# A change to a kernel

A Trainium2 kernel in raw Bass. Each change is traced through the code before it is run; then its result is given, and at the end why.

## The inputs

The reference program's inputs, by name, type and shape:

~~~text
x: float32 [3125, 256]
src: int32 [50000]
dst: int32 [50000]
L0_gnn_W1: float32 [256, 256]
L0_gnn_att_src1: float32 [8, 32]
L0_gnn_att_dst1: float32 [8, 32]
L0_gnn_b1: float32 [256]
L0_gnn_W2: float32 [256, 256]
L0_gnn_att_src2: float32 [1, 256]
L0_gnn_att_dst2: float32 [1, 256]
L0_gnn_b2: float32 [256]
L0_mix_Wq: float32 [256, 256]
L0_mix_Wkv: float32 [512, 256]
L0_mix_Wproj: float32 [256, 256]
L0_mix_bproj: float32 [256]
L0_ffn_W_gat: float32 [256, 16]
L0_ffn_att_src: float32 [4, 4]
L0_ffn_att_dst: float32 [4, 4]
L0_ffn_b_gat: float32 [16]
L0_ffn_ln_gamma: float32 [16]
L0_ffn_ln_beta: float32 [16]
L0_ffn_W1: float32 [4, 256, 512]
L0_ffn_b1: float32 [4, 512]
L0_ffn_W2: float32 [4, 512, 256]
L0_ffn_b2: float32 [4, 256]
L0_ffn_edge_index: int32 [2, 32768]
L1_gnn_W: float32 [256, 256]
L1_gnn_att_src: float32 [8, 32]
L1_gnn_att_dst: float32 [8, 32]
L1_gnn_bias: float32 [256]
L1_gnn_gamma: float32 [256]
L1_gnn_beta: float32 [256]
L1_mix_kln_weight: float32 [8, 1, 32]
L1_mix_kln_bias: float32 [8, 1, 32]
L1_mix_vln_weight: float32 [8, 1, 32]
L1_mix_vln_bias: float32 [8, 1, 32]
L1_ffn_router_w: float32 [32, 256]
L1_ffn_router_b: float32 [32]
L1_ffn_W1: float32 [32, 256, 64]
L1_ffn_b1: float32 [32, 64]
L1_ffn_W2: float32 [32, 64, 256]
L1_ffn_b2: float32 [32, 256]
~~~

## The kernel

This version passes the check below. Parts that the changes do not touch are left out, as marked.

~~~python
from contextlib import ExitStack
import concourse.bass as bass
import numpy as np
from concourse import mybir
from concourse.alu_op_type import AluOpType as ALU
F32 = mybir.dt.float32
BF16 = mybir.dt.bfloat16
I32 = mybir.dt.int32
ACT = mybir.ActivationFunctionType
AX = mybir.AxisListType.X
P = 128
N = 3125
T = -(-N // P)
TAIL = N - (T - 1) * P
C = 256
# ... lines 16 to 20 left out
G = 8
S2 = G // 2
EARLY = 2
AHEAD = 3
NBUF = 4
EW = 19
# ... lines 27 to 32 stand in the diff
    def __init__(self, name, edges, tiles, j, c):
        self.name, self.edges, self.tiles, self.J = name, edges, tiles, j
        self.W = c + 16
# ... lines 36 to 38 left out
        assert self.Q * P >= edges + 2 * P
        self.L = j * P
MAIN = EdgeSet("m", 50000, T, 25, 256)
# ... lines 42 to 45 left out
def _passes():
    out = list(PASSES)
    for g, (es, c) in enumerate(GATS):
# ... lines 49 to 51 left out
        if g == 0:
            out += [("q", 2 * TB * 2), ("kv", T), ]
        out.append((f"h{g}", T))
        if g == 0:
            out += [("mixo", T), ("aT", T), ("proj", T)]
# ... lines 57 to 63 stand in the diff
        at += k
    return base
BASE = _passes()
# ... lines 67 to 72 left out
def build(nc, A, out):
    ctx = ExitStack()
    with ctx:
        def sb(name, shape, dt=F32):
            return ctx.enter_context(nc.sbuf_tensor(name, shape, dt))
        def dram(name, shape, dt=F32):
            return nc.dram_tensor(name, shape, dt, kind="Internal").ap()
        sems = {}
        def S(name):
            if name not in sems:
                sems[name] = ctx.enter_context(nc.semaphore(name))
            return sems[name]
        arena = sb("arena", [P, 29904])
        R1 = arena[:, 0:6800]
        R2 = arena[:, 6800:13600]
        R4 = arena[:, 13600:21200]
        R3 = arena[:, 21200:29904]
        X = sb("X", [P, T, C])
        oneh = sb("oneh", [P, 2, G, P])
        onehB = sb("onehB", [P, 2, G, P], BF16)
        onehT = sb("onehT", [P, G, P], BF16)
# ... lines 94 to 97 left out
        ones = sb("ones", [P, P])
        iota = sb("iota", [P, MAIN.Q])
# ... lines 100 to 114 left out
        seam = {e.name: sb("seam_" + e.name, [1, 4, H8, 16]) for e in (MAIN, FFN)}
        t128 = {e.name: sb("t128_" + e.name, [P, e.steps]) for e in (MAIN, FFN)}
        steps = {e.name: sb("steps_" + e.name, [65, e.steps], I32) for e in (MAIN, FFN)}
# ... lines 118 to 127 stand in the diff
        st6 = sb("st6", [P, TB, 6])
        rstd = sb("rstd", [P, T])
        epsc = sb("epsc", [P, 1])
        BD = sb("BD", [P, 2, 132])
        mask = sb("mask", [P, 132])
        b1T = sb("b1T", [P, 16])
        rwT = sb("rwT", [P, 2, EXP1])
        gates = sb("gates", [P, T, EXP0])
        dcol = sb("dcol", [P, 8])
# ... lines 137 to 141 left out
        def nodes(region):
            return region[:, 0:T * C].rearrange("p (t c) -> p t c", t=T)
        XT = R3[:, 0:2 * T * P].rearrange("p (k n) -> p k n", k=2)
# ... lines 145 to 194 left out
        wT = R3[:, 6400:8448].rearrange("p (k o m) -> p k o m", k=2, o=8)
        qT = R4[:, 0:2 * T * P].rearrange("p (k n) -> p k n", k=2)
        K0 = nodes(R1)
        V0 = R2[:, 0:T * 258].rearrange("p (t a w) -> p t a w", t=T, a=2)
        AO = nodes(R1)
        eluT = oneh[:, :, :, :].rearrange("p a b c -> p (a b c)")
        K1, V1 = nodes(R1), nodes(R4)
        W1e = R4[:, 0:4096].rearrange("p (e k f) -> p e k f", e=EXP0, k=2)
        W2e = R2[:, 0:4096].rearrange("p (e k f) -> p e k f", e=EXP0, k=4)
# ... lines 204 to 221 stand in the diff
                table[:, at(step, n)], engines=(engine,), min_val=0, max_val=last, bass_reorder=False,
                skip_runtime_bounds_check_because="the tables are clamped when they are built")[1]
        def at(start, n):
            return slice(start, start + n) if isinstance(start, int) else bass.ds(start, n)
        def bank(b):
            return PS[:, b, :]
        class Chain:
# ... lines 229 to 236 left out
            def loop(self, count, per, body, first=0):
                self.n -= first * per
                n0 = self.n
                with self.eng.Fori(first, count) as i:
                    self.i, self.K = i, per
                    body(i)
                    assert self.n - n0 == per, (self.n - n0, per)
                    self.i = None
                self.n = n0 + per * count
        def consume(eng, name, fn):
            base, n = BASE[name]
            if n == T:
                with eng.Fori(0, T // TB) as i:
                    for k in range(TB):
                        t = i * TB + k
                        eng.wait_ge(S("bank_full"), t + (base - 4))
                        fn(t, k).then_inc(S("bank_free"), 1)
            else:
                for t in range(n):
                    eng.wait_ge(S("bank_full"), t + base - 4)
                    fn(t, t % TB).then_inc(S("bank_free"), 1)
            eng.wait_ge(S("bank_free"), base + n)
        def fill(eng, name, fn):
            base, n = BASE[name]
            eng.wait_ge(S("bank_free"), base)
            for t in range(n):
                if t >= TB:
                    eng.wait_ge(S("bank_free"), t + base - 4)
                fn(t, t % TB).then_inc(S("bank_full"), 1)
        @block.sync
        def _(sp):
            def load(dst, src, name):
                sp.dma_start(dst, src).then_inc(S(name), 16)
            load(pkS, A["src"].rearrange("(p c) -> p c", p=125), "ld_edges")
            load(pkD, A["dst"].rearrange("(p c) -> p c", p=125), "ld_edges")
# ... lines 272 to 277 stand in the diff
            sp.dma_start(pk["m"][0:50000].rearrange("(p c) -> p c", p=125), pkS).then_inc(S("pkm_st"), 16)
            for e in (MAIN, FFN):
                n = e.Q * P + P - e.edges
                w = n // 16
                assert n % 16 == 0 and w <= P or e is FFN
                for o in range(0, w, P):
                    k = min(P, w - o)
                    sp.dma_start(pk[e.name][e.edges + 16 * o:e.edges + 16 * (o + k)].rearrange("(p c) -> p c", c=16),
# ... lines 286 to 295 left out
            def store_low(es, k):
# ... lines 297 to 299 left out
                sp.wait_ge(S("low_ready"), k + 1)
                sp.dma_start(v[0:(nb - 1) * P].rearrange("(b p) i -> p b i", p=P), low3[:, 0:nb - 1, :]).then_inc(S("low_st"), 16)
                sp.dma_start(v[(nb - 1) * P:es.Q], low3[0:16, nb - 1, :]).then_inc(S("low_st"), 16)
                sp.wait_ge(S("low_st"), 32 * (k + 1))
                sp.dma_start(low[es.name].rearrange("(j r i) -> j r i", r=16, i=P),
                             lowQ[es.name].rearrange("(r j i) -> j r i", r=16, i=P)).then_inc(S("low_order"), 16)
            def load_lows(g, es):
                n0 = rounds_before(g)
                def one(r, b, first):
                    if not first:
                        sp.wait_ge(S("low_used"), r + (n0 - 1))
                    sp.dma_start(lows[:, b, :], low[es.name][at(r * 2048, 2048)].unsqueeze(0).to_broadcast((P, 2048))
                                 ).then_inc(S(f"ld_low{b}"), 16)
                sp.wait_ge(S("records"), g + 1)
                sp.wait_ge(S("low_order"), 32 if g else 16)
# ... lines 315 to 320 left out
            sp.wait_ge(S("pk_st"), 48)
            sp.wait_ge(S("pkm_st"), 16)
            sp.wait_ge(S("rank_ready"), 1)
            load_prep(MAIN, 0)
            store_low(MAIN, 0)
            sp.wait_ge(S("prep_done"), 1)
# ... lines 327 to 329 left out
            def row(i, name, sem):
# ... lines 331 to 336 left out
                load(brow[:, i, 0:n], v.unsqueeze(0).to_broadcast((P, n)), sem)
# ... lines 338 to 341 left out
            for g, (es, c) in enumerate(GATS):
                if g:
                    sp.wait_ge(S("fin_done"), g)
# ... lines 345 to 350 left out
                if g == 3:
                    sp.wait_ge(S("mix1_kv"), 1)
# ... lines 353 to 364 left out
                sp.wait_ge(S("h_copied"), g + 1)
                sp.dma_start(tab[g].rearrange("(t p) w -> p t w", p=P), Hv(c)[:, :, 0:c + 8]).then_inc(S("tab_st"), 16)
                if g == 0:
                    for b in range(2):
                        sp.wait_ge(S(f"scat{b}"), 8 * SC)
                    sp.wait_ge(S("sort_room"), 1)
# ... lines 371 to 375 left out
                if g == 0:
                    for b in range(2):
                        sp.wait_ge(S(f"scat{b}"), 16 * SC)
                    sp.dma_start(pk["f"][0:FFN.edges].rearrange("(p c) -> p c", p=P),
                                 srt2.rearrange("(p c) w -> p (c w)", p=P)).then_inc(S("pk_st"), 16)
                    sp.wait_ge(S("pk_st"), 64)
                if g == 2:
                    sp.wait_ge(S("att_used"), 3)
                    row(0, "L0_ffn_ln_beta", "ld_b2")
                    sp.wait_ge(S("fin_done"), 3)
                    load(W1e[:, :, :, :].rearrange("p e k f -> p (e k) f"), A["L0_ffn_W1"].rearrange("e (k p) f -> p (e k) f", p=P), "ld_moe")
                    load(W2e[:, :, :, :].rearrange("p e k f -> p (e k) f"), A["L0_ffn_W2"].rearrange("e (k p) f -> p (e k) f", p=P), "ld_moe")
                    load(b1e, A["L0_ffn_b1"].rearrange("e (k p) -> (e k) p", p=P), "ld_moe")
                    load(b2e, A["L0_ffn_b2"].rearrange("e c -> (e c)").unsqueeze(0).to_broadcast((P, EXP0 * C)), "ld_moe")
                    sp.wait_ge(S("moe0_done"), 1)
                if g == 3:
                    sp.wait_ge(S("att_used"), 4)
                    row(0, "L1_gnn_gamma", "ld_b2")
                    row(1, "L1_gnn_beta", "ld_b2")
            sp.wait_ge(S("fin_done"), 4)
# ... lines 396 to 411 stand in the diff
            L(pool.memset(ident[:, :], 0.0))
            L(pool.affine_select(out=ident[:, :], in_=ident[:, :], compare_op=ALU.not_equal, fill=1.0,
                                 base=0, pattern=[[-1, P]], channel_multiplier=1))
            L(pool.tensor_copy(identB[:, :], ident[:, :]))
            L(pool.memset(ones[:, :], 1.0))
            L(pool.affine_select(out=ltri, in_=ones[:, :], compare_op=ALU.is_gt, fill=0.0,
                                 base=0, pattern=[[1, P]], channel_multiplier=-1))
            L(pool.affine_select(out=offd, in_=ones[:, :], compare_op=ALU.not_equal, fill=0.0,
# ... lines 420 to 431 left out
            pool.sem_inc(S("consts"), 1)
            for p in range(2):
                pool.wait_ge(S("rank_ready"), p + 1)
                dst = (srt1, srt2)[p]
                def body(i, p=p, dst=dst):
                    for b in range(2):
# ... lines 438 to 441 left out
                        pool.sem_inc(S("pool_turn"), 1)
                        for u in range(G):
                            pool.indirect_dma_start(
                                out=dst, out_offset=bass.IndirectOffsetOnAxis(ap=idx_s[:, b, u:u + 1], axis=0),
                                in_=dat_s[:, b, u:u + 1], in_offset=None).then_inc(S(f"scat{b}"), 16)
                body(0)
                L.loop(SC // 16, 4, body, first=1)
            for g, (es, c) in enumerate(GATS):
                sp_rows = rows(g)
                pool.wait_ge(S("tab_st"), 16 * (g + 1))
                def gather(b, g=g, c=c, sp_rows=sp_rows):
                    pool.sem_inc(S("pool_turn"), 1)
                    for u in range(G):
                        pool.indirect_dma_start(
                            out=sp_rows[:, b, u, 0:c + 8], out_offset=None, in_=tab[g],
                            in_offset=bass.IndirectOffsetOnAxis(ap=idx[:, b, u:u + 1], axis=0),
# ... lines 458 to 465 left out
                    gather(b)
                with pool.Fori(1, es.groups // NBUF) as i:
# ... lines 468 to 473 stand in the diff
            tt, ts, stt = v.tensor_tensor, v.tensor_scalar, v.scalar_tensor_tensor
            def tell(name, k=1):
                v.sem_inc(S(name), k)
            def scan(out_, d0, d1, init, o0, o1):
                return v.tensor_tensor_scan(out_, d0, d1, init, o0, o1)
            tell("bank_free", TB)
            tell("step_done", 4)
            tell("group_done", NBUF)
            tell("moe_free", 4)
# ... lines 483 to 488 stand in the diff
            v.wait_ge(S("ld_edges"), 32)
            L(ts(pkD, pkD, 12, None, ALU.logical_shift_left))
# ... lines 491 to 493 left out
            L(ts(srtV[0], srtV[0], 12, None, ALU.logical_shift_left))
            L(tt(srtV[0], srtV[0], srtT, ALU.bitwise_or))
            def sort_pass(p):
# ... lines 497 to 513 left out
                v.wait_ge(S("offsets"), p + 1)
# ... lines 515 to 523 left out
            def consts_of(es, k):
# ... lines 525 to 528 left out
                last = [(slice(0, P), slice(0, nb - 1)), (slice(0, 16), slice(nb - 1, nb))]
                for ps_, bs in last:
                    A_, B_, C_, D_ = (q[ps_, bs, :] for q in (a, b, c, d))
# ... lines 532 to 645 left out
            def fetch_s(g, es):
# ... lines 647 to 653 left out
                def onehots(r, b):
                    v.wait_ge(S(f"ld_low{b}"), (r - b) * 8 + 16 * (loads_before(g, b) + 1) if isinstance(r, int)
                              else half_of(r, b) * 16 + 16 * (loads_before(g, b) + 1))
                    ts(place[:, b, :], lows[:, b, :], chan[:, :], None, ALU.is_equal).then_inc(S("low_used"), 1)
# ... lines 658 to 662 left out
                def take(r, b):
                    for hf in range(2):
                        v.wait_ge(S("s_ps"), r * 2 + (2 * n0 + hf + 1))
# ... lines 666 to 669 left out
                        v.wait_ge(S("s_free"), r * 2 + (2 * n0 + hf + 3))
# ... lines 671 to 722 left out
            def edges(g, es, c):
                nm = es.name
                R, A_ = rows(g), Av(c)
# ... lines 726 to 732 left out
                def onehots(n, b):
                    v.wait_ge(S("staged"), n + (gb + 1))
                    tt(drel[:, b % 2, :].rearrange("p (k a) -> p k a", a=2),
                       stage[:, b, :, 16].rearrange("p (k a) -> p k a", a=2),
                       t128[nm][:, at(n * S2, S2)].unsqueeze(2).to_broadcast((P, S2, 2)),
                       ALU.subtract).then_inc(S("rel_done"), 1)
# ... lines 739 to 742 left out
                def group(n, b, more):
# ... lines 744 to 746 left out
                    v.tensor_reduce(zd[:, :, :], bank(6)[:, 0:3 * G * H8].rearrange("p (u k h) -> p u h k", u=G, k=3),
                                    AX, ALU.add).then_inc(S("z_done"), 1)
                    v.wait_ge(S("z_done"), n * 4 + (4 * gb + 1))
                    tt(zz[:, :, :, :], stage[:, b, :, 0:16].rearrange("p u (k h) -> p u k h", k=2),
                       zd[:, :, :].unsqueeze(2).to_broadcast((P, G, 2, H8)), ALU.add).then_inc(S("z_done"), 1)
# ... lines 752 to 755 left out
                    tt(zd[:, :, :], zz[:, :, 0, :], zz[:, :, 1, :], ALU.subtract).then_inc(S("z_done"), 1)
                    v.wait_ge(S("z_done"), n * 4 + (4 * gb + 4))
                    ts(zd[:, :, :], zd[:, :, :], 0.0, None, ALU.min).then_inc(S("z_ready"), 1)
# ... lines 759 to 767 left out
                def add_up(n):
# ... lines 769 to 775 left out
                    v.sem_inc(S("group_done"), 1)
# ... lines 777 to 785 left out
            def finish(g, es, c):
                H, A_ = Hv(c), Av(c)
                s_, d_ = H[:, :, c:c + 8], H[:, :, c + 8:c + 16]
                den, mx = A_[:, :, c:c + 8], A_[:, :, c + 8:c + 16]
# ... lines 790 to 810 left out
                L(tt(a_, a_, n3[1].unsqueeze(3).to_broadcast((P, T, H8, c // 8)), ALU.mult))
                L(tt(h_, h_, n3[2].unsqueeze(3).to_broadcast((P, T, H8, c // 8)), ALU.mult))
                L(tt(A_[:, :, 0:c], A_[:, :, 0:c], H[:, :, 0:c], ALU.add))
                v.wait_ge(S("ld_b"), (32, 48, 80, 96)[g])
                L(tt(A_[:, :, 0:c], A_[:, :, 0:c], brow[:, 2, 0:c].unsqueeze(1).to_broadcast((P, T, c)), ALU.add))
            def fill_records(es):
# ... lines 817 to 822 stand in the diff
            elu1(R4[:, 0:2 * T * P], "q")
            tell("q_ready")
            v.wait_ge(S("kv_copied"), 1)
            elu1(R1[:, 0:T * C], "k")
# ... lines 827 to 837 left out
            def mixo(i):
                for k in range(TB):
                    v.wait_ge(S("bank_full"), i * TB + (k + base - 4))
# ... lines 841 to 847 left out
                    v.sem_inc(S("bank_free"), 1)
# ... lines 849 to 926 left out
            with v.Fori(0, T // TB) as i:
                for e in range(EXP0):
                    for k in range(TB):
                        o = e * TB + k
                        if e:
                            v.wait_ge(S("moe_free"), i * nE + (o - TB + 1 + 4))
# ... lines 933 to 937 left out
                        v.wait_ge(S("moe_full"), i * nE + (o + 1 + 2 * TB))
# ... lines 939 to 941 left out
            v.wait_ge(S("moe_free"), 4 + nE * (T // TB))
            tell("moe0_done")
            XN = nodes(R2)
# ... lines 945 to 986 left out
            ts(meanS, bank(0)[:, 0:C], 1.0 / N, None, ALU.mult).then_inc(S("bank_free"), 1)
# ... lines 988 to 992 left out
            ts(varS, bank(0)[:, 0:C], 1.0 / N, None, ALU.mult).then_inc(S("bank_free"), 1)
# ... lines 994 to 999 left out
            L(tt(out3, out3, varS.unsqueeze(1).to_broadcast((P, T, C)), ALU.mult))
            L(tt(out3, out3, bc(1), ALU.add))
            L(tt(X[:, :, :], X[:, :, :], out3, ALU.add))
            tell("fin_done")
            tell("bn_done")
# ... lines 1005 to 1012 stand in the diff
            mx = rowsum[:, 0:T]
            L(v.tensor_reduce(mx, lg, AX, ALU.max))
            L(tt(eq, lg, mx.unsqueeze(2).to_broadcast((P, T, 32)), ALU.is_equal))
            rev = small4[:, 0:32]
            L(ts(rev, iota[:, 0:32], -1.0, 32.0, ALU.mult, ALU.add))
# ... lines 1018 to 1053 stand in the diff
            act = s.activation
            def copy(out_, in_):
                return act(out_, in_, ACT.Copy)
            def tell(name, k=1):
                s.sem_inc(S(name), k)
            def to_xt(g):
                consume(s, f"xT{g}", lambda t, k: copy(XT[:, :, bass.ds(t * P, P)],
# ... lines 1061 to 1064 left out
            def gat(g, es, c):
# ... lines 1066 to 1075 left out
                def down(t, k):
                    w = min(4, es.J - 4 * t) * P
                    return copy(SA[:, 4 * t * P:4 * t * P + w], bank(k)[:, 0:w])
                consume(s, f"sA{g}", down)
                Er = E.rearrange("p (r j) w -> p j r w", j=es.J)
                def up(t, k):
                    w = min(4, es.J - 4 * t)
                    for q in range(w):
                        ins = copy(Er[:, 4 * t + q, :, 8:16], bank(k)[:, q * P:(q + 1) * P].rearrange("p (r h) -> p r h", h=H8))
                    return ins
# ... lines 1086 to 1088 left out
                def stage_in(n, b):
# ... lines 1090 to 1098 left out
                    else:
                        copy(idx[:, b, :], stage[:, b, :, 17]).then_inc(S("staged"), 1)
                def turned(n, b):
                    s.wait_ge(S("turned_ps"), n + (gb + 1))
                    copy(onehT[:, :, :], bank(4).bitcast(BF16).rearrange("p (u e) -> p u e", u=G)).then_inc(S("turned"), 1)
                    if gb or not isinstance(n, int) or n > 1:
                        s.wait_ge(S("group_done"), n + (gb + NBUF - 1))
                    copy(oneh[:, b % 2, :, :], onehB[:, b % 2, :, :]).then_inc(S("oneh_copied"), 1)
# ... lines 1107 to 1120 left out
                last = es.groups // NBUF - 1
# ... lines 1122 to 1183 left out
            with s.Fori(0, T // TB) as i:
                for e in range(EXP0):
                    s.wait_ge(S("moe_full"), i * (EXP0 * TB) + (e + 1) * TB)
                    for f in range(4):
                        for hf in range(2):
# ... lines 1189 to 1191 left out
                            act(hh[:, e % 2, f, hf * 320:(hf + 1) * 320], bank(4 + m % 4)[:, 0:320], ACT.Gelu,
                                bias=b1T[:, col:col + 1]).then_inc(S("hid_free"), 1)
# ... lines 1194 to 1199 left out
            gat(3, *GATS[3])
            s.wait_ge(S("bn_var"), 1)
            std(R2[:, C:2 * C], R2[:, C:2 * C], epsc[:, 0:1])
# ... lines 1203 to 1224 stand in the diff
            def turn(out_, in_, k=P):
                return pe.transpose(out_, in_, ident[0:k, 0:k])
            pe.wait_ge(S("consts"), 1)
            def sort_offsets(p):
                B = DIGITS[p][1]
                pe.wait_ge(S("counts_ready"), p + 1)
                mm(bank(7)[:, 0:B], ltri, sCnt[:, 0:B], start=True, stop=False)
                mm(bank(7)[:, 0:B], offd, sGex[:, 0:B], start=False, stop=True).then_inc(S("offsets"), 1)
            sort_offsets(0)
            def prepare(es, k):
# ... lines 1235 to 1247 left out
                mm(bank(6)[0:n, 0:es.Q], sel0[:, 0:n], dsb[es.name][:, 0, :], start=True, stop=True).then_inc(S("firsts_ps"), 1)
                pe.wait_ge(S("leave_ready"), k + 1)
                mm(bank(5)[:, 0:es.steps], ones[0:n, :], cmpT[0:n, 0:es.steps], start=True, stop=True).then_inc(S("tiles_ps"), 1)
# ... lines 1251 to 1270 left out
            def gat(g, es, c):
# ... lines 1272 to 1274 left out
                def find(r, b):
                    pe.wait_ge(S("low_used"), r + (n0 + 1))
                    for hf in range(2):
                        pe.wait_ge(S("s_free"), r * 2 + (2 * n0 + hf + 1))
# ... lines 1279 to 1290 left out
                def down(t, kk):
                    for q in range(min(4, es.J - 4 * t)):
                        ins = turn(bank(kk)[:, q * P:(q + 1) * P], s_cols(g)[:, (4 * t + q) * P:(4 * t + q + 1) * P])
                    return ins
                fill(pe, f"sA{g}", down)
                for n in range(2):
                    pe.wait_ge(S("end_ready"), 2 * g + n + 1)
                    mm(bank(7)[0:1, 0:P], dcol[:, 0:1], ident[:, :], start=True, stop=True).then_inc(S("end_row"), 1)
# ... lines 1299 to 1302 left out
                def up(t, kk):
                    for q in range(min(4, es.J - 4 * t)):
                        j = 4 * t + q
                        ins = turn(bank(kk)[:, q * P:(q + 1) * P], SA[:, j * P:(j + 1) * P])
                    return ins
# ... lines 1308 to 1313 left out
                def turns(n, b):
                    pe.wait_ge(S("oneh_ready"), n + (gb + 1))
                    pe.wait_ge(S("turned"), n + gb) if gb or not isinstance(n, int) or n else None
# ... lines 1317 to 1319 left out
                def fetch(n):
                    pe.wait_ge(S("turned"), n + (gb + 1))
# ... lines 1322 to 1342 left out
                last = es.groups // NBUF - 1
# ... lines 1344 to 1361 left out
            def context(Kv, rhs):
                for a in range(2):
                    for t in range(T):
                        kk = P if t < T - 1 else TAIL
# ... lines 1366 to 1400 left out
            turn(bank(7)[:, 0:16], b1e, 16).then_inc(S("b1_ps"), 1)
            pe.wait_ge(S("b1_ready"), 1)
            pe.wait_ge(S("fin_done"), 3)
            pe.sem_inc(S("hid_free"), 4)
            pe.sem_inc(S("moe_full"), 2 * TB)
            with pe.Fori(0, T // TB) as i:
# ... lines 1407 to 1415 left out
                def down_proj(e):
                    pe.wait_ge(S("hid_free"), i * 32 + (4 + 8 * (e + 1)))
                    for k in range(TB):
                        o = e * TB + k
                        pe.wait_ge(S("moe_free"), i * (EXP0 * TB) + (o + 1))
# ... lines 1421 to 1441 left out
            fill(pe, "mix1o", mix1o)
# ... lines 1443 to 1445 left out
            for n, src in enumerate((Av(C), nodes(R4))):
                pe.wait_ge(S("bn_in"), n + 1)
                for t in range(T):
                    kk = P if t < T - 1 else TAIL
# ... lines 1450 to 1456 stand in the diff
            pe.wait_ge(S("xn_ready"), 5)
            x_turn("xT4", nodes(R1))
            pe.wait_ge(S("xt_ready"), 5)
# ... lines 1460 to 1505 stand in the diff
        'L0_mix_bproj', 'L0_ffn_W_gat', 'L0_ffn_att_src', 'L0_ffn_att_dst', 'L0_ffn_b_gat', 'L0_ffn_ln_gamma',
        'L0_ffn_ln_beta', 'L0_ffn_W1', 'L0_ffn_b1', 'L0_ffn_W2', 'L0_ffn_b2', 'L0_ffn_edge_index', 'L1_gnn_W',
        'L1_gnn_att_src', 'L1_gnn_att_dst', 'L1_gnn_bias', 'L1_gnn_gamma', 'L1_gnn_beta', 'L1_mix_kln_weight',
        'L1_mix_kln_bias', 'L1_mix_vln_weight', 'L1_mix_vln_bias', 'L1_ffn_router_w', 'L1_ffn_router_b',
        'L1_ffn_W1', 'L1_ffn_b1', 'L1_ffn_W2', 'L1_ffn_b2']
# ... lines 1511 to 1523 left out
~~~

## The check

Each version is built for the chip and then run in the instruction-level simulator with its race detector on. The run must end, and the outputs must be finite and agree with the reference within bounds. A version can fail by a data race, a semaphore race, a deadlock, NaN or inf, wrong values, a read of memory that it has not written, or a refusal by the build. The simulator fills memory that was never written with NaN and refuses most reads of bytes that still belong to an earlier tile.

## Change 1, to the kernel above

~~~diff
--- before.py
+++ after.py
@@ -27,6 +27,9 @@
 FFN_NODES = 16 * 128
 EXP0, F0 = 4, 512
 EXP1, F1 = 32, 64
+SLOTS = (N + EXP1 * (P - 1)) // P
+SB, TURN = 4, 8
+assert SLOTS % TURN == 0
 TB = 5
 TOK = TB * P
 class EdgeSet:
@@ -57,7 +60,7 @@
         if g == 1:
             out += [("prep_f", 9)]
         out += [(f"sA{g}", -(-es.J // 4)), (f"sB{g}", -(-es.J // 4))]
-    out += [("bnm", 1), ("bnv", 1), ("xT4", T), ("rt", T), ("ohT", T), ("chosen", 10)]
+    out += [("bnm", 1), ("bnv", 1), ("xT4", T), ("rt", T)]
     base, at = {}, 5
     for n, k in out:
         base[n] = (at, k)
@@ -118,10 +121,10 @@
         tI, tP, cI = ({k: v[32 * q:32 * q + 1, :] for k, v in steps.items()} for q in range(3))
         rowc = sb("rowc", [1, 3, H8, 16])
         chan = sb("chan", [P, 1])
-        zrow = oneh[:, :, :, :].rearrange("p a b c -> p (a b c)")[0:1, 1024:1536]
         rowsum = sb("rowsum", [P, 200])
         small3 = oneh[:, :, :, :].rearrange("p a b c -> p (a b c)")[:, 0:4 * T * H8].rearrange(
             "p (q t h) -> p q t h", q=4, t=T)
+        zeros = oneh[:, :, :, :].rearrange("p a b c -> p (a b c)")[:, 0:C]
         small4 = onehT[:, :, :].rearrange("p a b -> p (a b)").bitcast(F32)
         carry = sb("carry", [P, 1])
         mv = sb("mv", [P, T, 2])
@@ -204,18 +207,26 @@
         hh = R1[:, 0:2 * 4 * TOK].rearrange("p (b f n) -> p b f n", b=2, f=4)
         b1e = R2[0:16, 4096:4224]
         b2e = R2[:, 4300:4300 + EXP0 * C]
-        W1x = R4[:, 0:4096].rearrange("p (k m) -> p k m", k=2)
-        W2r = R2[:, 0:4096].rearrange("p (j c) -> p j c", j=16)
-        b1r = R2[0:16, 4096:4224]
-        b2r = R2[0:32, 4300:4556]
-        rwr = R2[0:32, 4600:4856]
-        ohE = R4[0:32, 4100:4100 + T * P]
-        experts = R3[0:32, 6400:6528]
-        chosenB = R3[:, 6600:6600 + T * P // 2].bitcast(BF16)
-        expertOf = R3[:, 8300:8316]
-        hm = R1[:, 0:2 * TOK].rearrange("p (b n) -> p b n", b=2)
-        ohS = R1[0:32, 2000:2000 + TOK]
-        ha = R1[:, 1300:1300 + TOK].rearrange("p (b n) -> p b n", b=2)
+        W2x = arena[0:65, 6800:6800 + EXP1 * C]
+        W1x = arena[:, 15000:19096].rearrange("p (k m) -> p k m", k=2)
+        lg = arena[:, 19100:19900].rearrange("p (t e) -> p t e", t=T)
+        eq = arena[:, 19900:20700].rearrange("p (t e) -> p t e", t=T)
+        b1r = arena[0:32, 20700:20764]
+        rwr = arena[0:32, 20800:21056]
+        b1c = R3[0:64, 6500:6532]
+        before = R3[:, 0:(T + 1) * EXP1].rearrange("p (t e) -> p t e", e=EXP1)
+        bins = R3[:, 1000:1000 + SLOTS * EXP1].rearrange("p (q e) -> p q e", e=EXP1)
+        lower = R3[:, 3000:3128]
+        used, upto, first = (R3[:, 3200 + 32 * q:3232 + 32 * q] for q in range(3))
+        ints = onehT[:, :, :].rearrange("p a b -> p (a b)").bitcast(I32)
+        slotI, w1_at, w2_at = ints[:, 0:T], ints[0:1, 32:32 + SLOTS], ints[0:1, 96:96 + SLOTS]
+        xs = R3[:, 0:2048].rearrange("p (b k c) -> p b k c", b=2, k=SB)
+        ys = R3[:, 2048:4096].rearrange("p (b k c) -> p b k c", b=2, k=SB)
+        xsT = R3[:, 4096:4608].rearrange("p (b k n) -> p b k n", b=2, k=2)
+        w1s = R3[:, 4608:4864].rearrange("p (b k f) -> p b k f", b=2, k=2)
+        hs = R3[0:65, 4864:5120].rearrange("p (b n) -> p b n", b=2)
+        xs_dram = dram("xs", (SLOTS * P, C))
+        ys_dram = dram("ys", (SLOTS * P, C))
         block = ctx.enter_context(nc.Block())
         def offsets(engine, table, step, n, last):
             return nc.values_load_multi_w_load_instructions(
@@ -272,6 +283,8 @@
             load(srtT, A["L0_ffn_edge_index"][0].rearrange("(p c) -> p c", p=P), "ld_fedges")
             load(srtV[0], A["L0_ffn_edge_index"][1].rearrange("(p c) -> p c", p=P), "ld_fedges")
             sp.wait_ge(S("x_cleared"), 1)
+            sp.dma_start(xs_dram.rearrange("(q p) c -> p q c", p=P),
+                         zeros[:, :].unsqueeze(1).to_broadcast((P, SLOTS, C))).then_inc(S("xs_clear"), 16)
             load(X[:, 0:T - 1, :], A["x"][0:(T - 1) * P, :].rearrange("(t p) c -> p t c", p=P), "ld_x")
             load(X[0:TAIL, T - 1, :], A["x"][(T - 1) * P:N, :], "ld_x")
             sp.wait_ge(S("packed"), 1)
@@ -396,16 +409,37 @@
             for k in range(2):
                 load(W1x[:, k, :].rearrange("p (e f) -> p e f", e=EXP1),
                      A["L1_ffn_W1"][:, k * P:(k + 1) * P, :].rearrange("e p f -> p e f"), "ld_moe1")
-            load(W2r, A["L1_ffn_W2"].rearrange("(j e) f c -> (e f) j c", e=2), "ld_moe1")
-            load(b1r, A["L1_ffn_b1"].rearrange("(j e) f -> j (e f)", e=2), "ld_moe1")
-            load(b2r, A["L1_ffn_b2"], "ld_moe1")
+            load(W2x[0:64, :].rearrange("f (e c) -> f e c", e=EXP1), A["L1_ffn_W2"].rearrange("e f c -> f e c"), "ld_moe1")
+            load(W2x[64:65, :], A["L1_ffn_b2"].rearrange("e c -> (e c)").unsqueeze(0), "ld_moe1")
+            load(b1r, A["L1_ffn_b1"], "ld_moe1")
             load(rwr, A["L1_ffn_router_w"], "ld_moe1")
             sp.wait_ge(S("bn_done"), 1)
             row(0, "L1_ffn_router_b", "ld_rb")
-            sp.wait_ge(S("moe1_done"), 1)
-            sp.dma_start(out[0:(T - 1) * P, :].rearrange("(t p) c -> p t c", p=P), X[:, 0:T - 1, :]).then_inc(S("st_out"), 16)
+            xv = xs_dram.rearrange("(m k p) c -> m p k c", k=SB, p=P)
+            yv = ys_dram.rearrange("(m k p) c -> m p k c", k=SB, p=P)
+            def tiles_at(v, m):
+                return (v[m] if isinstance(m, int) else v[bass.ds(m, 1)].rearrange("m p k c -> (m p) k c"))
+            sp.sem_inc(S("ys_st0"), 16)
+            sp.sem_inc(S("ys_st1"), 16)
+            sp.wait_ge(S("xs_st"), 16 * T)
+            for b in range(2):
+                sp.dma_start(xs[:, b, :, :], tiles_at(xv, b)).then_inc(S(f"ld_xs{b}"), 16)
+            last = SLOTS // TURN - 1
+            with sp.Fori(0, last) as i:
+                for b in range(2):
+                    sp.wait_ge(S("xs_ps"), i * TURN + SB * (b + 1))
+                    sp.dma_start(xs[:, b, :, :], tiles_at(xv, i * 2 + (b + 2))).then_inc(S(f"ld_xs{b}"), 16)
+                    sp.wait_ge(S("ys_copied"), i * TURN + (SB * (b + 1) + 2))
+                    sp.dma_start(tiles_at(yv, i * 2 + b), ys[:, b, :, :]).then_inc(S(f"ys_st{b}"), 16)
+            for b in range(2):
+                sp.wait_ge(S("ys_copied"), last * TURN + SB * (b + 1) + 2)
+                sp.dma_start(tiles_at(yv, last * 2 + b), ys[:, b, :, :]).then_inc(S(f"ys_st{b}"), 16)
+            for b in range(T // TB):
+                sp.wait_ge(S("out_done"), b + 1)
+                t0, t1 = b * TB, min((b + 1) * TB, T - 1)
+                sp.dma_start(out[t0 * P:t1 * P, :].rearrange("(t p) c -> p t c", p=P), X[:, t0:t1, :]).then_inc(S("st_out"), 16)
             sp.dma_start(out[(T - 1) * P:N, :], X[0:TAIL, T - 1, :]).then_inc(S("st_out"), 16)
-            sp.wait_ge(S("st_out"), 32)
+            sp.wait_ge(S("st_out"), 16 * (T // TB + 1))
         @block.gpsimd
         def _(pool):
             L = Chain(pool, "pool_chain")
@@ -468,6 +502,23 @@
                     for b in range(NBUF):
                         pool.wait_ge(S("staged"), i * NBUF + (b + 1 + groups_before(g)))
                         gather(b)
+            XN = nodes(R1)
+            pool.wait_ge(S("slots_ready"), 1)
+            pool.sem_inc(S("pool_turn"), 1)
+            for t in range(T):
+                k = P if t < T - 1 else TAIL
+                pool.indirect_dma_start(
+                    out=xs_dram, out_offset=bass.IndirectOffsetOnAxis(ap=slotI[0:k, t:t + 1], axis=0),
+                    in_=XN[0:k, t, :], in_offset=None).then_inc(S("xs_st"), 16)
+            for b in range(2):
+                pool.wait_ge(S(f"ys_st{b}"), 16 * (SLOTS // TURN + 1))
+            pool.sem_inc(S("pool_turn"), 1)
+            for t in range(T):
+                k = P if t < T - 1 else TAIL
+                pool.indirect_dma_start(
+                    out=XN[0:k, t, :], out_offset=None, in_=ys_dram,
+                    in_offset=bass.IndirectOffsetOnAxis(ap=slotI[0:k, t:t + 1], axis=0),
+                ).then_inc(S(f"ys_got{t // TB}"), 16)
         @block.vector
         def _(v):
             L = Chain(v, "dve_chain")
@@ -483,6 +534,7 @@
             tell("pair_done", 2)
             tell("s_free", 2)
             L(v.memset(X[:, T - 1, :], 0.0))
+            L(v.memset(zeros, 0.0))
             tell("x_cleared")
             L(v.memset(padT[:, :], PADV))
             L(v.memset(epsc[:, :], 1e-5))
@@ -817,6 +869,7 @@
                 L(v.tensor_copy(EV(es)[:, :, 16:19], dsb[es.name][:, :, :].rearrange("p k q -> p q k")))
                 tell("records")
             v.wait_ge(S("ld_x"), 32)
+            v.wait_ge(S("xs_clear"), 16)
             score_weights(0, *GATS[0])
             norm(0, nodes(R2))
             v.wait_ge(S("q_copied"), 1)
@@ -1005,8 +1058,6 @@
             norm(3, nodes(R1))
             v.wait_ge(S("ld_rb"), 16)
             base, _ = BASE["rt"]
-            lg = R1[:, 0:T * 32].rearrange("p (t e) -> p t e", t=T)
-            eq = R1[:, 1000:1000 + T * 32].rearrange("p (t e) -> p t e", t=T)
             v.wait_ge(S("xt_used"), 1)
             consume(v, "rt", lambda t, k: tt(lg[:, bass.ds(t, 1), :].rearrange("p a e -> p (a e)"), bank(k)[:, 0:32],
                                              brow[:, 0, 0:32], ALU.add))
@@ -1018,36 +1069,70 @@
             L(tt(eq, eq, rev.unsqueeze(1).to_broadcast((P, T, 32)), ALU.mult))
             L(v.tensor_reduce(mx, eq, AX, ALU.max))
             L(tt(lg, eq, mx.unsqueeze(2).to_broadcast((P, T, 32)), ALU.is_equal))
-            L(v.memset(zrow, 0.0))
-            L(ts(experts, ones[0:32, :], chan[0:32, :], None, ALU.mult))
-            half = dcol[:, 0:1]
-            L(ts(half, chan[:, :], 64.0, None, ALU.is_ge))
-            L(ts(expertOf, iota[:, 0:16], 2.0, half, ALU.mult, ALU.add))
+            real = dcol[:, 0:1]
+            L(ts(real, chan[:, :], float(TAIL), None, ALU.is_lt))
+            L(ts(lg[:, T - 1, :], lg[:, T - 1, :], real, None, ALU.mult))
+            L(ts(lower, iota[:, 0:P], chan[:, :], None, ALU.is_gt))
+            L(v.memset(before[:, 0, :], 0.0))
+            for t in range(T):
+                L(tt(before[:, t + 1, :], before[:, t, :], lg[:, t, :], ALU.add))
             tell("choice")
-            consume(v, "ohT", lambda t, k: v.tensor_copy(ohE[:, bass.ds(t * P, P)], bank(k)[0:32, 0:P]))
-            tell("ohT_ready")
-            v.wait_ge(S("chosen"), 1)
-            def out_block(i):
-                L(v.tensor_copy(ohS, ohE[:, bass.ds(i * TOK, TOK)]))
-                v.sem_inc(S("block_choice"), 1)
-                for j in range(16):
-                    for hf in range(2):
-                        n = 2 * j + hf
-                        v.wait_ge(S("relu_done"), i * 32 + (n + 5))
-                        if hf == 0:
-                            v.wait_ge(S("w2_done"), i * 16 + (j + 1))
-                        stt(out=hm[:, j % 2, hf * 320:(hf + 1) * 320],
-                            in0=chosenB[:, bass.ds(i * TOK + hf * 320, 320)],
-                            scalar=expertOf[:, j:j + 1], in1=ha[:, hf, :], op0=ALU.is_equal,
-                            op1=ALU.mult).then_inc(S("pair_done"), 1)
-                v.wait_ge(S("out_full"), i + 1)
-                for b in range(3):
-                    w = 2 if b < 2 else 1
-                    x = X[:, bass.ds(i * TB + 2 * b, w), :].rearrange("p a c -> p (a c)")
-                    L(stt(out=x, in0=bank(b)[:, 0:w * C], scalar=0.0, in1=x, op0=ALU.max, op1=ALU.add))
-                v.sem_inc(S("out_free"), 1)
-            L.loop(T // TB, 4, out_block)
-            tell("moe1_done")
+            v.wait_ge(S("places_ps"), 1)
+            L(ts(first, iota[:, 0:32], 128.0, None, ALU.mult))
+            cmp_ = bins[:, 0:32, 0:T]
+            L(v.tensor_copy(used, bank(7)[:, 0:32]))
+            L(tt(cmp_, used.unsqueeze(2).to_broadcast((P, 32, T)), first[:, 0:T].unsqueeze(1).to_broadcast((P, 32, T)),
+                 ALU.is_gt))
+            L(v.tensor_reduce(used, cmp_, AX, ALU.add))
+            L(scan(upto, used, used, 0.0, ALU.add, ALU.max))
+            L(tt(first, upto, used, ALU.subtract))
+            L(ts(first, first, float(P), None, ALU.mult))
+            for hf, (t0, t1) in enumerate(((0, 13), (13, T))):
+                L(tt(eq[:, t0:t1, :], bank(5 + hf)[:, 0:(t1 - t0) * 32].rearrange("p (t e) -> p t e", e=32),
+                     first.unsqueeze(1).to_broadcast((P, t1 - t0, 32)), ALU.add))
+            L(tt(eq, eq, lg, ALU.mult))
+            L(v.tensor_reduce(mx, eq, AX, ALU.add))
+            L(v.tensor_copy(slotI, mx))
+            tell("slots_ready")
+            L(tt(bins, upto.unsqueeze(1).to_broadcast((P, SLOTS, 32)),
+                 iota[:, 0:SLOTS].unsqueeze(2).to_broadcast((P, SLOTS, 32)), ALU.is_le))
+            own = rowsum[:, 32:32 + SLOTS]
+            L(v.tensor_reduce(own, bins, AX, ALU.add))
+            L(ts(own, own, float(EXP1 - 1), float(F1), ALU.min, ALU.mult))
+            L(v.tensor_copy(w1_at, own[0:1, :]))
+            L(ts(own, own, float(C // F1), None, ALU.mult))
+            L(v.tensor_copy(w2_at, own[0:1, :]))
+            L(v.memset(hs[64:65, :, :], 1.0))
+            tell("owners_ready")
+            tell("xs_copied", 2)
+            tell("ys_copied", 2)
+            def turned(n, b):
+                v.wait_ge(S("xs_ps"), n + 1)
+                v.wait_ge(S("up_ps"), n + 1)
+                v.tensor_copy(xsT[:, b, :, :], bank(b)[:, 0:C].rearrange("p (k n) -> p k n", k=2)
+                              ).then_inc(S("xs_copied"), 1)
+            def result(n, k, i):
+                v.wait_ge(S("down_ps"), n + 3)
+                if k % SB == 0:
+                    v.wait_ge(S(f"ys_st{k // SB}"), i * 16 + 16)
+                v.tensor_copy(ys[:, k // SB, k % SB, :], bank(4 + k % 2)[:, 0:C]).then_inc(S("ys_copied"), 1)
+            def turn8(i, end):
+                for k in range(TURN):
+                    if k + 2 < TURN or not end:
+                        turned(i * TURN + (k + 2), k % 2)
+                    result(i * TURN + k, k, i)
+            turned(0, 0)
+            turned(1, 1)
+            last = SLOTS // TURN - 1
+            with v.Fori(0, last) as i:
+                turn8(i, False)
+            turn8(last, True)
+            XN = nodes(R1)
+            for b in range(T // TB):
+                v.wait_ge(S(f"ys_got{b}"), 16 * TB)
+                q = slice(b * TB, (b + 1) * TB)
+                L(stt(out=X[:, q, :], in0=XN[:, q, :], scalar=0.0, in1=X[:, q, :], op0=ALU.max, op1=ALU.add))
+                tell("out_done")
         @block.scalar
         def _(s):
             L = Chain(s, "act_chain")
@@ -1203,22 +1288,27 @@
             tell("bn_std")
             node_std(3)
             s.wait_ge(S("b1_ps"), 2)
-            L(copy(b1T[:, :], bank(7)[:, 0:16]))
+            L(copy(b1c, bank(7)[0:64, 0:32]))
             L(copy(rwT[:, :, :], bank(7)[:, 64:128].rearrange("p (k e) -> p k e", k=2)))
             tell("b1_ready")
             to_xt(4)
             tell("xt_used")
-            consume(s, "chosen", lambda t, k: copy(chosenB[:, t * 320:(t + 1) * 320], bank(k)[:, 0:320]))
-            tell("chosen")
-            tell("relu_done", 4)
-            with s.Fori(0, T // TB) as i:
-                for j in range(16):
-                    for hf in range(2):
-                        n = 2 * j + hf
-                        s.wait_ge(S("pair_full"), i * 32 + (n + 1))
-                        s.wait_ge(S("pair_done"), i * 32 + (n + 1))
-                        act(ha[:, hf, :], bank(3 + n % 4)[:, 0:320], ACT.Relu,
-                            bias=b1T[:, j:j + 1]).then_inc(S("relu_done"), 1)
+            s.wait_ge(S("owners_ready"), 1)
+            tell("hs_ready", 2)
+            def turn8(i, end):
+                w1 = offsets(mybir.EngineType.Activation, w1_at, i * TURN, TURN, (EXP1 - 1) * F1)
+                for k in range(TURN):
+                    n, b = i * TURN + k, k % 2
+                    s.wait_ge(S("up_ps"), n + 1)
+                    copy(w1s[:, b, :, :], W1x[:, :, bass.ds(w1[k], F1)]).then_inc(S("w1_ready"), 1)
+                    s.wait_ge(S("up_ps"), n + 3)
+                    s.wait_ge(S("down_ps"), n + 1)
+                    act(hs[0:64, b, :], bank(2 + b)[0:64, 0:P], ACT.Relu,
+                        bias=b1c[:, bass.ds(w1[k] // F1, 1)]).then_inc(S("hs_ready"), 1)
+            last = SLOTS // TURN - 1
+            with s.Fori(0, last) as i:
+                turn8(i, False)
+            turn8(last, True)
         @block.tensor
         def _(pe):
             mm = pe.matmul
@@ -1450,7 +1540,7 @@
                     ins = mm(bank(0)[:, 0:C], ones[0:kk, :], src[0:kk, t, 0:C], start=(t == 0), stop=(t == T - 1))
                 ins.then_inc(S("bank_full"), 1)
             pe.wait_ge(S("ld_moe1"), 16 * 6)
-            turn(bank(7)[:, 0:16], b1r, 16)
+            turn(bank(7)[0:64, 0:32], b1r, 32)
             for k in range(2):
                 ins = turn(bank(7)[:, 64 + 32 * k:96 + 32 * k], rwr[:, k * P:(k + 1) * P], 32)
             ins.then_inc(S("b1_ps"), 1)
@@ -1460,46 +1550,48 @@
             pe.wait_ge(S("b1_ready"), 2)
             product("rt", lambda k: rwT[:, k, :], 32)
             pe.wait_ge(S("choice"), 1)
-            chosen = R1[:, 0:T * 32].rearrange("p (t e) -> p t e", t=T)
-            fill(pe, "ohT", lambda t, kk: turn(bank(kk)[0:32, 0:P], chosen[:, t, :]))
-            pe.wait_ge(S("ohT_ready"), 1)
-            fill(pe, "chosen", lambda t, kk: mm(bank(kk)[:, 0:320], experts, ohE[:, t * 320:(t + 1) * 320],
-                                                start=True, stop=True))
-            pe.wait_ge(S("chosen"), 1)
-            pe.sem_inc(S("w2_done"), 2)
-            pe.sem_inc(S("out_free"), 1)
-            with pe.Fori(0, T // TB) as i:
-                def up_pair(j):
-                    for hf in range(2):
-                        n = 2 * j + hf
-                        pe.wait_ge(S("relu_done"), i * 32 + (n + 1))
-                        cols = bass.ds(i * TOK + hf * 320, 320)
-                        for k in range(2):
-                            ins = mm(bank(3 + n % 4)[:, 0:320], W1x[:, k, j * P:(j + 1) * P], XT[:, k, cols],
-                                     start=(k == 0), stop=(k == 1))
-                        ins.then_inc(S("pair_full"), 1)
-                def out_of(k):
-                    return bank(k // 2)[:, (k % 2) * C:(k % 2 + 1) * C]
-                def down_pair(j):
-                    pe.wait_ge(S("pair_done"), i * 32 + (2 + 2 * (j + 1)))
-                    for k in range(TB):
-                        ins = mm(out_of(k), hm[:, j % 2, k * P:(k + 1) * P], W2r[:, j, :], start=False, stop=False,
-                                 skip_group_check=True)
-                    ins.then_inc(S("w2_done"), 1)
-                up_pair(0)
-                pe.wait_ge(S("out_free"), i + 1)
-                for b in range(3):
-                    mm(bank(b)[:, 0:512], zrow[0:1, 0:P], zrow[0:1, :], start=True, stop=False, skip_group_check=True)
-                pe.wait_ge(S("block_choice"), i + 1)
-                for k in range(TB):
-                    mm(out_of(k), ohS[:, k * P:(k + 1) * P], b2r, start=False, stop=False, skip_group_check=True)
-                for j in range(16):
-                    if j < 15:
-                        up_pair(j + 1)
-                    down_pair(j)
-                for b in range(3):
-                    ins = mm(bank(b)[:, 0:512], zrow[0:1, 0:P], zrow[0:1, :], start=False, stop=True, skip_group_check=True)
-                ins.then_inc(S("out_full"), 1)
+            for hf, (t0, t1) in enumerate(((0, 13), (13, T))):
+                mm(bank(5 + hf)[:, 0:(t1 - t0) * 32], lower, lg[:, t0:t1, :].rearrange("p t e -> p (t e)"),
+                   start=True, stop=False)
+                mm(bank(5 + hf)[:, 0:(t1 - t0) * 32], ones[:, :], before[:, t0:t1, :].rearrange("p t e -> p (t e)"),
+                   start=False, stop=True)
+            mm(bank(7)[:, 0:32], ones[:, :], before[:, T, :], start=True, stop=True).then_inc(S("places_ps"), 1)
+            pe.wait_ge(S("owners_ready"), 1)
+            pe.sem_inc(S("up_ps"), 2)
+            pe.sem_inc(S("down_ps"), 2)
+            def turn_x(n, k, i):
+                if k % SB == 0:
+                    pe.wait_ge(S(f"ld_xs{k // SB % 2}"), i * 16 + 16)
+                pe.wait_ge(S("xs_copied"), n + 1)
+                for h in range(2):
+                    ins = turn(bank(k % 2)[:, h * P:(h + 1) * P], xs[:, k // SB % 2, k % SB, h * P:(h + 1) * P])
+                ins.then_inc(S("xs_ps"), 1)
+            def up(n, b):
+                pe.wait_ge(S("xs_copied"), n + 3)
+                pe.wait_ge(S("w1_ready"), n + 1)
+                pe.wait_ge(S("hs_ready"), n + 1)
+                for h in range(2):
+                    ins = mm(bank(2 + b)[0:64, 0:P], w1s[:, b, h, :], xsT[:, b, h, :], start=(h == 0), stop=(h == 1))
+                ins.then_inc(S("up_ps"), 1)
+            def down(n, b, at_):
+                pe.wait_ge(S("hs_ready"), n + 3)
+                pe.wait_ge(S("ys_copied"), n + 1)
+                mm(bank(4 + b)[:, 0:C], hs[:, b, :], W2x[:, bass.ds(at_, C)], start=True, stop=True).then_inc(S("down_ps"), 1)
+            def turn8(i, end):
+                w2 = offsets(mybir.EngineType.PE, w2_at, i * TURN, TURN, (EXP1 - 1) * C)
+                for k in range(TURN):
+                    if k + 2 < TURN or not end:
+                        turn_x(i * TURN + (k + 2), k + 2 if k + 2 < TURN else k + 2 - TURN, i if k + 2 < TURN else i + 1)
+                    if k + 1 < TURN or not end:
+                        up(i * TURN + (k + 1), (k + 1) % 2)
+                    down(i * TURN + k, k % 2, w2[k])
+            turn_x(0, 0, 0)
+            turn_x(1, 1, 0)
+            up(0, 0)
+            last = SLOTS // TURN - 1
+            with pe.Fori(0, last) as i:
+                turn8(i, False)
+            turn8(last, True)
 _OUTS = [((N, C), "float32")]
 _INS = ['x', 'src', 'dst', 'L0_gnn_W1', 'L0_gnn_att_src1', 'L0_gnn_att_dst1', 'L0_gnn_b1', 'L0_gnn_W2',
         'L0_gnn_att_src2', 'L0_gnn_att_dst2', 'L0_gnn_b2', 'L0_mix_Wq', 'L0_mix_Wkv', 'L0_mix_Wproj',
~~~

### Trace

1. Hunks in order.
 - Constants: `SLOTS`, `SB=4`, `TURN=8`. The `ohT` and `chosen` bank passes are dropped.
 - `zrow` is replaced by `zeros`, which is columns 0:256 of `oneh`.
 - New views: `W2x`, `W1x`, `lg`, `eq`, `b1r`, `rwr` in the arena; `before`, `bins`, `lower`, `used/upto/first`, `xs`, `ys`, `xsT`, `w1s`, `hs`, `b1c` in R3; `ints` in `onehT`; two DRAM tensors.
 - sync: clear of `xs_dram`, new weight loads, streaming of `xs`/`ys`, per-block output stores.
 - gpsimd: scatter by `slotI`, gather back into R1.
 - vector: memset of `zeros`, wait on `xs_clear`, rank and slot arithmetic, `turned`/`result`, final add.
 - scalar: `b1c`, weight selection, Relu.
 - tensor: b1 turn, rank matmuls into banks 5, 6, 7, then `turn_x`, `up`, `down` on banks 0-1, 2-3, 4-5.

2. Sizes. T = 25, TAIL = 53. SLOTS = (3125 + 4064)//128 = 56, which is 7 turns of 8, so `last` = 6. The sum of ceil(n_e/128) is at most 56, so every slot index fits.

3. Arena. `W2x` covers columns 6800:14992, `W1x` 15000:19096, `lg` 19100:19900, `eq` 19900:20700, `b1r` to 20764, `rwr` to 21056. None overlap, and all end before R3 at 21200. Are R2 and R4 free when the loads start? The loads follow `sp.wait_ge(S("fin_done"), 4)`, and the printed `tell("fin_done")` beside `tell("bn_done")` comes after `varS` is used. `ld_moe1` receives 2+1+1+1+1 = 6 loads, matching `16 * 6`.

4. `zeros`. It is memset before `tell("x_cleared")`, and the DMA reads it after `x_cleared`. The vector engine waits `xs_clear` 16 before `score_weights(0, ...)`. Whether sort or preparation lines use `oneh` in between is left out, so nothing rests on that. All 7168 rows of `xs_dram` are cleared, so unfilled slots read as zero.

5. Ranks. `lower[p,j]` is 1 for j > p, so the first matmul gives an exclusive prefix inside a tile; `ones` with `before` adds earlier tiles. Widths are 416 and 384 fp32 columns, inside one bank, and each pair has start then stop. Bank 7 was read by the scalar copies before `b1_ready`, which PE awaited. `places_ps` is on the last matmul, and the Trainium skill's TensorE page says matmuls complete in program order, so banks 5 and 6 are also complete. `used > 128*t` summed over 25 t gives the ceiling; the scan gives its running sum. Values are correct.

6. Does `lower`/`before` overwrite XT while PE reads it? XT is R3 0:6400. The vector engine has consumed all 25 `rt` banks, each filled by a completed matmul, so XT is finished with.

7. Scatter and gather. `slotI` is `ints[:, 0:25]`, complete before `slots_ready`. R1 now keeps the normalised rows, since `lg` and `eq` moved out. `xs_st` reaches 16*25 = 400. Each `ys_st{b}` gets 16 plus 7 stores = 128, equal to `16 * (SLOTS // TURN + 1)`. `ys_got` gets 5*16 = 80, as awaited. Indices are unique within a DMA. These close.

8. Streaming counters. `xs_copied` starts at 2, so `turn_x(n)` waiting n+1 requires turned(n-2). `up(n)` waits n+3 = turned(n), and `hs_ready` n+1 = Relu(n-2). Relu(n) waits `up_ps` n+3 = up(n) and `down_ps` n+1 = down(n-2). `down(n)` waits `hs_ready` n+3 and `ys_copied` n+1. At n = 0 the primed 2s satisfy the reuse waits. At i = 3, k = 6, `turn_x(32)` waits `ld_xs0` >= 4*16+16 = 80: one initial load and four loop loads, the fourth issued at i = 3. At the last turn result(48) waits `ys_st0` >= 112 = 16 + 6*16. Sync issues the i-th reload before waiting for that turn's results, so there is no cycle.

9. Operand checks. `w1` is at most 1984 plus 64 = 2048; `w2` at most 7936 plus 256 = 8192. `hs` has 65 rows with row 64 set to 1, against `W2x` with b2 in row 64. `w1[k] // F1` and the merge `"m p k c -> (m p) k c"` with m of size 1 depend on builder behaviour that is not printed; they stay small risks.

10. R3 reuse between the slot stage and the stream. `bins` is R3 columns 1000:2792. `xs` is R3 columns 0:2048: buffer 0 is 0:1024, buffer 1 is 1024:2048. So `bins` shares 1000:1024 with buffer 0 and 1024:2048 with buffer 1. Who orders the two?
 The vector order is `L(v.tensor_copy(slotI, mx))`, `tell("slots_ready")`, and only then `L(tt(bins, upto..., ALU.is_le))`, which writes `bins`, and `L(v.tensor_reduce(own, bins, AX, ALU.add))`, which reads it. `tell("owners_ready")` follows both.
 The gpsimd scatter starts on `slots_ready` 1. Sync runs `sp.wait_ge(S("xs_st"), 16 * T)` and then immediately `sp.dma_start(xs[:, b, :, :], tiles_at(xv, b))` for b = 0 and 1.

11. Is another wait in that path? Sync's preceding wait is `bn_done`; `ys_st0` and `ys_st1` are its own increments. `xs_st` comes only from the scatters, whose sole printed vector dependency is `slots_ready`, told before `bins` is rewritten. `owners_ready` is awaited by PE and ScalarE only, and neither gates the first two loads. So the chain slots_ready, scatter, xs_st, load runs beside the vector's write and read of `bins`. The scatters take long enough that the vector may usually finish first, but duration is not an order. The Trainium skill's overview page says engines synchronise only through semaphores and that unsynchronised access to the same memory is a real hazard.

12. The remaining R3 views. `before` (0:832) is read by PE before `places_ps`, hence before `slots_ready`; safe. `ys` (2048:4096) overlaps `bins`, `lower` and `first`, but it is written by the vector engine after chained work. `xsT`, `w1s` and `hs` lie beyond those. The later loads wait on `xs_ps`, which PE raises after `owners_ready`; only the first two loads are exposed.

13. Weighing. Arithmetic, counters and the drain to `out` (5 blocks plus the tail, 6*16) hold. The unordered overlap of the first `xs` loads with `bins` exists on every schedule as a missing order, whatever the timing. The forecast is that the race detector reports the DMA write into R3 1000:2048 against the vector's accesses of `bins`. Builder refusal in step 9 is the lesser alternative.

Verdict before the run: it fails with a data race (chance of passing: 5 in 100).

### Result

The version failed with a data race.

~~~text
RaceCondition: Single-core race (core 0)
WRITE(arena) without proper synchronization with prior op READ(arena) which is DVE instruction #6338, but this WRITE is only synchronized with DVE instructions through #6336. The current op is SDMA packets on HWDGE queue of SP (qSPDynamicHW) engines 0,1,2,3,4,5,6,7,8,9,10,11,12,13,14,15 (#162 on engine 0).
Prior Instruction I-7349 : DVE TensorReduce wait:S[dve_chain]>=1071 out=[dt.float32@rowsum_set+32:[[200, 128], [1, 56]]] in=[dt.float32@arena_set+22200:[[29904, 128], [32, 56], [1, 32]]] op=AluOpType.add axis=AxisListType.X  update:S[dve_chain]++1
Current Instruction I-287 :  SP DMACopy wait:S[xs_st]>=400 out=[dt.float32@arena_set+21200:[[29904, 128], [256, 4], [1, 256]]] in=[dt.float32@xs_set:[[256, 128], [32768, 4], [1, 256]]] queue=qSPDynamicHW mode=Copy oob_is_err=True cce_op=AluOpType.bypass single_packet=False ant_dge_precooked=True  update:S[ld_xs0]+=16
~~~

## Trying a fix

Steps 10 and 11 found it. The SP write at `arena` column 21200 with `ld_xs0` waits only `xs_st` 400. It knows DVE through #6336, not #6338, the reduce of `bins` at 22200. The load must also wait for `owners_ready`, told after that reduce.

~~~diff
--- before.py
+++ after.py
@@ -423,4 +423,5 @@
             sp.sem_inc(S("ys_st1"), 16)
             sp.wait_ge(S("xs_st"), 16 * T)
+            sp.wait_ge(S("owners_ready"), 1)
             for b in range(2):
                 sp.dma_start(xs[:, b, :, :], tiles_at(xv, b)).then_inc(S(f"ld_xs{b}"), 16)
~~~

`owners_ready` is told after the chained write and reduce of `bins`, so both first loads, into 21200:23248, now come after them; later loads follow in the same queue's program. No cycle arises, since the vector engine reaches that tell without any `xs` load. The semaphore rises once, so a third waiter alters no count. The remaining risk is a fault in the streaming stage that this stop hid, though its printed counters and buffer reuse trace clean. Chance of passing: 83 in 100.

The patched version passed the check.

The run confirms that one wait orders both first loads, and shows no further fault; the patched version was not run on a chip. The patch cures the fault. It gives up the overlap of those loads with the owner arithmetic. Moving `bins` to, say, column 4200 of `R3`, past `ys` and short of `b1c`, would keep that overlap on the printed lines, but no run tested it. It would then lie over part of `xsT` and all of `w1s` and `hs`, which the printed lines write only after the reduce of `bins`.

## Why change 1 failed

Here the DMA write needs a semaphore path from the earlier DVE read. Before the change neither `bins` nor the `xs` loads existed. The Trainium skill's overview calls unsynchronised access to the same memory a real hazard: a load landing between the write of `bins` and its reduce could change `own`, and so the weights selected. A chip could be harmed, depending on timing (not run).

The trace in hindsight. The forecast before the run was right, and steps 10 and 11 decided it.

One sentence in step 8 is false: "Sync issues the i-th reload before waiting for that turn's results". That holds for buffer 0 alone. Buffer 1's reload follows the wait for `ys_copied` at `i * TURN + 6`, the turn's first four results. There is still no cycle: `result(3)` needs tiles through 5, whose loads are already issued.

The pass of the patched version settles the doubt of step 9 over `w1[k] // F1` and the merged `m`, as far as build and simulator go. Step 4 leaves the use of `oneh` to left-out lines; the run reported no race there.

To carry over. When a change overlays a DMA load buffer on scratch, check that the semaphore chain releasing the load passes through a signal ordered after the last access to that scratch, read or write; here its last signal from the vector engine was `slots_ready`, told before the last write and the last read of `bins`.
